# A change to a kernel

A Trainium2 kernel in raw Bass for eight cores. Each change is traced through the code before it is run; then its result is given, and at the end why.

## The inputs

From the reference program:

~~~python
kernel_name = 'mk_sandwich_d1_jaxref_4096_87aedc'
def setup_inputs(seed: int = 0):
    np.random.seed(seed)
    _w = jnp.asarray
    def _L0_attn_setup():
        import jax, jax.numpy as jnp
        import numpy as np
        BLOCK_H = 32
        BLOCK_W = 32
        N_FEAT = 4096
        K_FEAT = 4096
        key = jax.random.key(seed)
        k1, k2, k3 = jax.random.split(key, 3)
        data = jax.random.normal(k1, (4, 1024, K_FEAT), dtype=jnp.float32)
        weight = jax.random.normal(k2, (N_FEAT, K_FEAT), dtype=jnp.float32) * 0.02
        nb, kb = (N_FEAT // BLOCK_H, K_FEAT // BLOCK_W)
        block_pattern = jax.random.randint(k3, (nb, kb), 0, 2, dtype=jnp.int32)
        mask = jnp.repeat(jnp.repeat(block_pattern, BLOCK_H, axis=0), BLOCK_W, axis=1)
        return {'data': data, 'weight': weight, 'mask': mask}
    _L0_attn_in = _L0_attn_setup()
    def _L0_ffn_setup():
        import jax, jax.numpy as jnp
        import numpy as np
        N_EXPERTS = 28
        TOP_K = 2
        RANK = 8
        LORA_ALPHA = 16
        SCALING = LORA_ALPHA / RANK
        TEMP = 1.0
        key = jax.random.key(seed)
        ks = jax.random.split(key, 5)
        B, S, D_IN, D_OUT = (4, 2048, 4096, 4096)
        x = jax.random.normal(ks[0], (B, S, D_IN), dtype=jnp.float32)
        base_W = jax.random.normal(ks[1], (D_OUT, D_IN), dtype=jnp.float32) * (1.0 / np.sqrt(D_IN))
        gate_W = jax.random.normal(ks[2], (N_EXPERTS, D_IN), dtype=jnp.float32) * (1.0 / np.sqrt(D_IN))
        lora_A = jax.random.normal(ks[3], (N_EXPERTS, RANK, D_IN), dtype=jnp.float32) * (1.0 / np.sqrt(D_IN))
        lora_B = jax.random.normal(ks[4], (N_EXPERTS, D_OUT, RANK), dtype=jnp.float32) * 0.01
        return {'x': x, 'base_W': base_W, 'gate_W': gate_W, 'lora_A': lora_A, 'lora_B': lora_B}
    _L0_ffn_in = _L0_ffn_setup()
    _d = {
        "L0_attn_data": _L0_attn_in["data"],
        "L0_attn_weight": _L0_attn_in["weight"],
        "L0_attn_mask": _L0_attn_in["mask"],
        "L0_ffn_base_W": _L0_ffn_in["base_W"],
        "L0_ffn_gate_W": _L0_ffn_in["gate_W"],
        "L0_ffn_lora_A": _L0_ffn_in["lora_A"],
        "L0_ffn_lora_B": _L0_ffn_in["lora_B"],
    }
    _x0 = _d["L0_attn_data"]
    _d["L0_attn_data"] = jax.random.normal(jax.random.fold_in(jax.random.key(seed), 1), (1, 16384, 4096), dtype=_x0.dtype)
    del _x0
    return _d
~~~

## The kernel

This version passes the check below. Parts that the changes do not touch are left out, as marked.

~~~python
import numpy as np
import ml_dtypes
import concourse.bass as bass
import concourse.mybir as mybir
from concourse.bass_utils import run_bass_kernel_spmd
F32 = mybir.dt.float32
BF16 = mybir.dt.bfloat16
I32 = mybir.dt.int32
AF = mybir.ActivationFunctionType
ALU = mybir.AluOpType
AX = mybir.AxisListType
NEG_BIG = -1e30
EPS = 1e-5
RSQRT_SEED = 1597463007.0
D = 4096
T = 2048
NT = 16
KC = 32
SW = 512
NW = 256
# ... lines 21 to 23 left out
AGW = ER + NE
SCALING = 2.0
SLOT = 16 * SW
G0 = list(range(0, 8))
# ... lines 28 to 33 stand in the diff
        self.nw = nw
        self.col = col
        self.pieces = pieces
        self.tiles = tiles
# ... lines 38 to 49 stand in the diff
    for w, tiles in [(w, G0) for w in range(7)] + [(7, ALL)] + [
# ... lines 51 to 61 left out
JA, AG_ITEM, JB = jobs()
LAST_ITEM = JB[-2].pieces[1][0]
# ... lines 64 to 76 stand in the diff
            ages = {w: max(i for i in range(item) if slot_of[i] == w) for w in range(3)}
# ... lines 78 to 80 left out
    for item, where in enumerate(slot_of):
        same = [i for i in range(item) if slot_of[i] == where]
        out.append((where, same[-1] if same else None, len(same)))
# ... lines 84 to 116 stand in the diff
                yield "th", None, [t]
# ... lines 118 to 121 left out
    for job in JB[:8]:
        for sub in job.subs[:2]:
# ... lines 124 to 131 left out
    for sub in JB[7].subs[2:]:
        yield "tg", None, sub
        yield "b", JB[7], sub
    for job in JB[8:-2]:
        for sub in job.subs:
            yield "b", job, sub
    for job in JB[-2:]:
# ... lines 139 to 141 left out
        for job in JB[-2:]:
            yield "b", job, [t]
def narrow(job):
    return job.nw == NW
def direct(job):
    return job in JB[-2:]
class Count:
    def __init__(self):
        self.unit_free = []
# ... lines 151 to 155 left out
        self.rows_done = {}
# ... lines 157 to 163 stand in the diff
                self.rows_done[kind, tiles[0]] = ev
# ... lines 165 to 174 left out
            else:
                for t in tiles:
                    ev += 1
# ... lines 178 to 185 stand in the diff
                    self.mm_of[kind, job.n0, t] = m
                if tiles[-1] == job.tiles[-1]:
                    if len(job.pieces) == 2:
                        first += 1
                        self.item_free[job.pieces[0][0]] = ("ra", first)
# ... lines 191 to 201 stand in the diff
    ag = agf.reshape(KC, 128, AGW).transpose(1, 0, 2)
    lbf = np.zeros((256, D), dtype=f)
    lbf[:ER] = loraB.transpose(0, 2, 1).reshape(ER, D)
# ... lines 205 to 212 stand in the diff
                lb=c(lb, dtype=f).reshape(8, 128, 2 * SW),
                id=idm)
def build(nc, io):
    x_ap, xp_ap, y_ap = io["x"], io["xp"], io["y"]
    wtn, wtw, mk, bw = io["wtn"], io["wtw"], io["mk"], io["bw"]
    ag, lb, id_ap = io["ag"], io["lb"], io["id"]
    stg = {"a": nc.dram_tensor("stga", [NT, 128, D], BF16).ap(),
           "b": nc.dram_tensor("stgb", [NT, 128, D], BF16).ap()}
# ... lines 221 to 223 left out
    sb = lambda name, shape, dt: st_.enter_context(nc.sbuf_tensor(name, shape, dt))
    sem = lambda name: st_.enter_context(nc.semaphore(name))
# ... lines 226 to 255 stand in the diff
        return sst[:, off[name] + i:off[name] + i + n]
    def G(name, i=0, n=1):
        return gx[:, goff[name] + i:goff[name] + i + n]
    def slot(t):
        return xT[:, t * D:(t + 1) * D]
    def lhsT(t, k):
        return xT[:, t * D + k * 128:t * D + (k + 1) * 128]
    def slot3(t):
        return slot(t).rearrange("p (k z) -> p k z", k=KC, z=128)
    def wslot(item, n=SLOT):
        where = PLACE[item][0]
        if where == LAST_SLOT:
            return xT[:, 6 * D:8 * D]
# ... lines 269 to 287 stand in the diff
        b = n % NXR
        return misc[:, b * 2048:(b + 1) * 2048].bitcast(F32)
# ... lines 290 to 295 stand in the diff
    def lbt(j):
# ... lines 297 to 309 left out
    OUT = out_buffers()
    def fo(n):
# ... lines 312 to 321 stand in the diff
    s_x1w = pair("s_x1w"); c_tg = sem("c_tg")
    s_z = [sem(f"s_z{i}") for i in range(3)]
    s_fx = [sem(f"s_fx{i}") for i in range(3)]
    s_out = [sem(f"s_out{i}") for i in range(4)]
# ... lines 326 to 336 stand in the diff
            eng.wait_ge(free_sem[what], n)
# ... lines 338 to 342 left out
    NPIECE = 64
    with nc.Block() as block:
        @block.gpsimd
# ... lines 346 to 356 stand in the diff
                    g.wait_ge(c_mm, CNT.mm_of["b", JB[7].n0, G0[-1]])
                elif before is not None:
                    what, n = CNT.item_free[before]
                    g.wait_ge(free_sem[what], n)
# ... lines 361 to 371 stand in the diff
                    g.wait_ge(c_mm, CNT.jobs_out["b", before.n0,
                                                 before.tiles[-1]])
                else:
                    g.wait_ge(c_mr, NPIECE)
                g.dma_start(lbt(j), lb[JB[j].n0 // SW]).then_inc(s_lb[j % 2], 16)
            def b_piece(j, h):
                item = JB[j].pieces[h][0]
                weights(item, wslot(item), bw[JB[j].n0 // SW][h])
            def b_job(j):
# ... lines 381 to 416 stand in the diff
                a_piece(JA[j], 1)
# ... lines 418 to 431 left out
            b_piece(n - 1, 1)
# ... lines 433 to 449 stand in the diff
            def load_xr(t, c):
                n = t * 4 + c
# ... lines 452 to 457 stand in the diff
                                         c * 1024:(c + 1) * 1024]
# ... lines 459 to 502 left out
        def _(pe):
# ... lines 504 to 506 left out
            def bank(n):
                return ps[n % BANKS]
            def piece_ready(kind, item):
# ... lines 510 to 512 left out
                if kind == "a":
                    pe.wait_ge(c_wm, item + 1)
                else:
                    where, _, uses = PLACE[item]
                    pe.wait_ge(s_w[where], 16 * (uses + 1))
            def token_ready(kind, t):
# ... lines 519 to 525 stand in the diff
                for i, t in enumerate(tiles):
                    z8 = (t % 8) * 256
                    for c in range(2):
                        z = (c * 4 + i) * 128
                        ins = pe.transpose(
                            bank(n)[:].bitcast(BF16)[:, z:z + 128],
# ... lines 532 to 565 stand in the diff
                elif kind == "h":
# ... lines 567 to 575 left out
                    ins.then_inc(c_hs, 1)
                    u += 1
                else:
# ... lines 579 to 581 left out
                    for h, (item, k0, k1) in enumerate(job.pieces):
# ... lines 583 to 588 left out
                        for i, t in enumerate(tiles):
# ... lines 590 to 599 left out
                            if last and low:
                                wait_use(pe, s_lb, j)
                                if ("g", t) not in seen:
                                    seen.add(("g", t))
                                    pe.wait_ge(c_ev, CNT.rows_done["tg", t])
# ... lines 605 to 610 left out
                            if last:
                                ins.then_inc(c_mm, 1)
# ... lines 613 to 633 stand in the diff
                sc.wait_ge(c_ev, CNT.sub_done["b", t])
                for q in range(2):
                    n = 2 * t + q
                    b, uses = OUT[n]
                    if uses:
                        sc.wait_ge(s_out[b], 16 * uses)
# ... lines 640 to 648 stand in the diff
                if kind == "tg":
                    tg += 1
                    sc.wait_ge(c_tg, tg)
                    z = (tiles[0] % 8) * 128
                    sc.activation(
# ... lines 654 to 656 left out
                            "p (k z) -> p k z", k=2, z=512),
# ... lines 658 to 667 stand in the diff
                        sc.activation(slot(t)[:, q * 1024:(q + 1) * 1024],
                                      ps[u % BANKS][:].bitcast(BF16), AF.Copy
# ... lines 670 to 678 stand in the diff
                        sc.wait_ge(c_d, t // 4 + 1)
                        sc.activation(G("e", 0, 4), G("d", 0, 4), AF.Exp
                                      ).then_inc(c_e, 1)
                    u += 1
# ... lines 683 to 689 stand in the diff
                        if direct(job):
# ... lines 691 to 699 stand in the diff
                        sc.activation(p, p, AF.Square,
                                      accum_out=qcol[:, col:col + 1]
                                      ).then_inc(c_ev, 1)
                        ev += 1
                        u += 1
                        if direct(job):
# ... lines 706 to 708 left out
                                final(t - 1)
# ... lines 710 to 729 stand in the diff
            def vf(ins):
                ins.then_inc(c_v, 1)
                nv["n"] += 1
            def vw():
                v.wait_ge(c_v, nv["n"])
            def rsqrt(out, n):
                vw()
                vf(v.tensor_scalar(S("hv", 0, n), S("v1", 0, n), -0.5, None,
                                   ALU.mult))
                vf(v.tensor_scalar(out.bitcast(I32), S("v1", 0, n).bitcast(I32),
                                   -0.5, RSQRT_SEED, ALU.mult, ALU.add))
                for _ in range(3):
                    vw()
                    vf(v.tensor_tensor(S("t4", 0, n), out, out, ALU.mult))
                    vw()
                    vf(v.tensor_tensor(S("t4", 0, n), S("t4", 0, n),
                                       S("hv", 0, n), ALU.mult))
                    vw()
                    vf(v.scalar_tensor_tensor(out, S("t4", 0, n), 1.5, out,
# ... lines 749 to 758 stand in the diff
                                    AX.X, ALU.add).then_inc(c_mr, 1)
                v.wait_ge(c_mr, q0 + n)
                vf(v.tensor_scalar(bm[:, 2 * q0:2 * (q0 + n)],
                                   msum[:, 2 * q0:2 * (q0 + n)], 0.0, None,
                                   ALU.is_gt))
            def masked(job, h):
                item, k0, k1 = job.pieces[h]
                w3 = wslot(item).rearrange("p (k n) -> p k n", k=k1 - k0,
                                           n=job.nw)
# ... lines 768 to 775 stand in the diff
                        c = job.n0 // 32 + b
                        ins = v.tensor_scalar(w3[:, p0:p1, b * 32:(b + 1) * 32],
# ... lines 778 to 793 stand in the diff
                def cols(a):
                    return a[:, t0 * NCA:(t0 + n) * NCA].rearrange(
                        "p (t c) -> p t c", t=n, c=NCA)[:, :, 0:nc_]
                vf(v.tensor_reduce(S("asum", 0, n), cols(acol), AX.X, ALU.add))
                vf(v.tensor_reduce(S("qsum", 0, n), cols(qcol), AX.X, ALU.add))
                vw()
                vf(v.tensor_scalar(S("mu", 0, n), S("asum", 0, n), 1.0 / D,
                                   None, ALU.mult))
                vw()
                vf(v.tensor_tensor(S("t4", 0, n), S("mu", 0, n),
                                   S("mu", 0, n), ALU.mult))
                vw()
                vf(v.scalar_tensor_tensor(S("v1", 0, n), S("qsum", 0, n),
                                          1.0 / D, S("t4", 0, n), ALU.mult,
# ... lines 808 to 816 stand in the diff
                                              S("t4", 0, n), ALU.max, ALU.add))
                else:
                    vf(v.tensor_scalar(S("v1", 0, n), S("v1", 0, n), 0.0, EPS,
                                       ALU.max, ALU.add))
                rsqrt(S(rname, t0, n), n)
                vw()
                vf(v.scalar_tensor_tensor(S(mname, t0, n), S("mu", 0, n), -1.0,
                                          S(rname, t0, n), ALU.mult, ALU.mult))
                vw()
                return n
            def between(t):
# ... lines 828 to 831 left out
                for c in range(4):
# ... lines 833 to 838 left out
                    v.scalar_tensor_tensor(yc, yc, S("rA", t), xr(n), ALU.mult,
                                           ALU.add).then_inc(c_x1, 1)
# ... lines 841 to 847 left out
                vf(v.tensor_scalar(S("v1"), S("mv", 2 * (t % 2) + 1), EPS, None,
                                   ALU.add))
                rsqrt(S("r1", t % 2), 1)
                vw()
            def rows(t):
                wait_use(v, s_x1w, t)
# ... lines 854 to 868 stand in the diff
                    lg = S("lg", i * NE, NE)
                    v.wait_ge(c_hs, t + 1)
# ... lines 871 to 950 left out
            def last(t):
                v.wait_ge(s_fx[t % 3], 16 * (t // 3 + 1))
                for q in range(2):
                    n = 2 * t + q
                    v.wait_ge(c_fa, n - 15)
                    v.tensor_tensor(fo(n), fo(n),
                                    fx(t)[:, 2048 * q:2048 * (q + 1)],
# ... lines 958 to 1012 stand in the diff
# ... lines 1013 to 1029 left out
def kernel(L0_attn_data, L0_attn_weight, L0_attn_mask, L0_ffn_base_W,
           L0_ffn_gate_W, L0_ffn_lora_A, L0_ffn_lora_B):
    n_cores = 8
# ... lines 1033 to 1039 stand in the diff
        np.asarray(L0_ffn_base_W, dtype=np.float32),
        np.asarray(L0_ffn_gate_W, dtype=np.float32),
        np.asarray(L0_ffn_lora_A, dtype=np.float32),
        np.asarray(L0_ffn_lora_B, dtype=np.float32))
# ... lines 1044 to 1046 left out
    io["x"] = nc.dram_tensor("x", [T, D], F32, kind="ExternalInput").ap()
    io["xp"] = nc.dram_tensor("xp", [T, D], F32, kind="ExternalInput").ap()
    io["y"] = nc.dram_tensor("y", [T, D], F32, kind="ExternalOutput").ap()
    for nm, dt_ in (("wtn", F32), ("wtw", F32), ("mk", I32), ("bw", F32),
                    ("ag", F32), ("lb", F32), ("id", BF16)):
        io[nm] = nc.dram_tensor(nm, list(host[nm].shape), dt_,
# ... lines 1053 to 1063 left out
~~~

## The check

Each version is built for the chip and then run in the instruction-level simulator with its race detector on. The run must end, and the outputs must be finite and agree with the reference within bounds. A version can fail by a data race, a semaphore race, a deadlock, NaN or inf, wrong values, a read of memory that it has not written, or a refusal by the build. The simulator fills memory that was never written with NaN and refuses most reads of bytes that still belong to an earlier tile.

## Change 1, to the kernel above

~~~diff
--- before.py
+++ after.py
@@ -28,6 +28,7 @@
 G1 = list(range(8, 16))
 ALL = G0 + G1
 BANKS = 8
+NARROW = 4
 class Job:
     def __init__(self, n0, nw, col, pieces, tiles, sub=4):
         self.n0 = n0
@@ -38,12 +39,12 @@
         self.subs = [tiles[i:i + sub] for i in range(0, len(tiles), sub)]
 def jobs():
     a, b, n = [], [], 0
-    for j in range(2):
+    for j in range(NARROW):
         a.append(Job(j * NW, NW, j, [(n, 0, 32)], ALL))
         n += 1
-    for w, tiles in ((1, ALL), (2, ALL), (3, ALL), (4, G0), (5, G0), (6, G0),
+    for w, tiles in ((2, ALL), (3, ALL), (4, G0), (5, G0), (6, G0),
                      (7, ALL), (6, G1), (5, G1), (4, G1)):
-        a.append(Job(w * SW, SW, w + 1, [(n, 0, 16), (n + 1, 16, 32)], tiles))
+        a.append(Job(w * SW, SW, w + 2, [(n, 0, 16), (n + 1, 16, 32)], tiles))
         n += 2
     ag = [n]
     n += 1
@@ -64,13 +65,11 @@
 MISC_SLOT = 3
 LAST_SLOT = 4
 def places():
-    last_misc = JA[7].pieces[1][0]
+    last_misc = JA[8].pieces[1][0]
     slot_of = []
     for item in range(LAST_ITEM):
-        if item < 2:
-            slot_of.append(item)
-        elif item < last_misc:
-            slot_of.append([MISC_SLOT, 2, 0, 1][(item - 2) % 4])
+        if item < last_misc:
+            slot_of.append([0, 1, 2, MISC_SLOT][item % 4])
         elif item == last_misc:
             slot_of.append(MISC_SLOT)
         else:
@@ -84,33 +83,32 @@
     return out, last_misc
 PLACE, LAST_MISC = places()
 PACE = {2: (7, 11), 3: (7, 15), 4: (6, 11), 5: (6, 15), 6: (5, 11), 7: (5, 15)}
-NCA = 9
+NCA = 10
 NCB = 8
-WARM_TO = 5
-WARM = 16
-SHARED = 7
-AHEAD = 8
-BACKLOG = {7: [0, 1, 2, 3], 9: [4, 5, 6, 7], 11: [8, 9], 13: [10, 11],
-           15: [12, 13, 14, 15]}
+FIRST = """s0 0.0 s1 s2 1.0 s3 2.0 3.0 0.1 1.1 2.1 s4 3.1 s5 4.0 s6 4.1 s7 5.0
+5.1 6.0 6.1 7.0 7.1 0.2 1.2 2.2 s8 3.2 4.2 s9 5.2 s10 6.2 7.2 s11 8.0 8.1 s12
+9.0 9.1 s13 10.0 10.1 s14 11.0 11.1 s15 12.0 8.2 13.0 9.2 14.0 10.2 15.0 12.1
+13.1 14.1 15.1 11.2 12.2 13.2 14.2 15.2""".split()
 BEHIND = ({2: [0], 3: [1], 4: [2], 5: [3, 4], 6: [5], 7: [6, 7]},
           {3: [8], 4: [9], 5: [10], 6: [11, 12], 7: [13], 8: [14], 9: [15]})
 def steps():
-    done = 1
-    yield "tp", None, [0]
-    for t in range(NT):
-        while done < NT and done <= t + (1 if t < 4 else 2):
-            yield "tp", None, [done]
-            done += 1
-        yield "a", JA[0], [t]
-        for e in BACKLOG.get(t, []):
-            yield "a", JA[1], [e]
-    for job in JA[2:8]:
-        for sub in job.subs:
+    for word in FIRST:
+        if word[0] == "s":
+            yield "sm", None, [int(word[1:])]
+        else:
+            t, c = word.split(".")
+            yield "a", JA[int(c)], [int(t)]
+    for sub in JA[3].subs:
+        yield "a", JA[3], sub
+    for job in JA[4:9]:
+        for i, sub in enumerate(job.subs):
             yield "a", job, sub
-    for sub in JA[8].subs[:2]:
-        yield "a", JA[8], sub
+            if job in JA[4:6] and i % 2:
+                yield "vs", None, [4 * (2 * JA.index(job) - 8 + i // 2)]
+    for sub in JA[9].subs[:2]:
+        yield "a", JA[9], sub
     n = 0
-    for job in JA[8:]:
+    for job in JA[9:]:
         for sub in job.subs[-2:]:
             yield "a", job, sub
             for t in BEHIND[0].get(n, []):
@@ -157,7 +155,11 @@
         self.mm_of = {}
         ev = hu = m = first = st = 0
         for kind, job, tiles in steps():
-            if kind in ("tp", "th"):
+            if kind == "sm":
+                self.unit_free.append(("r0", tiles[0] + 1))
+            elif kind == "vs":
+                self.unit_free.append(("v0", tiles[0] // 4 + 1))
+            elif kind == "th":
                 for _ in range(4):
                     ev += 1
                     self.unit_free.append(("ev", ev))
@@ -178,8 +180,7 @@
                     m += 1
                     self.unit_free.append(("ev", ev))
                     self.out_of[kind, job.n0, t] = ev
-                    if not narrow(job) or m % 2:
-                        st += 1
+                    st += 1
                     if not direct(job):
                         self.store_of[kind, t] = st - 1
                     self.sub_done[kind, t] = ev
@@ -191,11 +192,22 @@
                     self.item_free[job.pieces[-1][0]] = ("mm", m)
                     self.jobs_out[kind, job.n0, tiles[-1]] = m
 CNT = Count()
+def units_of(what):
+    out, n = {}, 0
+    for kind, job, tiles in steps():
+        if kind == what:
+            out[tiles[0]] = n
+        n += (4 if kind == "th" else
+              1 if kind in ("tg", "sm", "vs") else len(tiles))
+    return out
+SUM_UNIT = units_of("sm")
+VAR_UNIT = units_of("vs")
 def host_layouts(W, mask, baseW, gateW, loraA, loraB):
     f = np.float32
     wp = W.reshape(8, SW, 128, 32).transpose(0, 2, 3, 1)
-    wtn = np.stack([wp[0][:, :, j * NW:(j + 1) * NW] for j in range(2)])
-    wtw = wp[1:].reshape(7, 128, 2, 16, SW).transpose(0, 2, 1, 3, 4)
+    wtn = np.stack([wp[j // 2][:, :, j % 2 * NW:(j % 2 + 1) * NW]
+                    for j in range(NARROW)])
+    wtw = wp[2:].reshape(6, 128, 2, 16, SW).transpose(0, 2, 1, 3, 4)
     mk = mask.reshape(8, 16, 32, 128, 32).transpose(0, 3, 1, 2, 4)
     bw = baseW.reshape(8, SW, 2, 16, 128).transpose(0, 2, 4, 3, 1)
     agf = np.concatenate([loraA.reshape(ER, D).T, gateW.T], axis=1)
@@ -205,8 +217,8 @@
     lb = lbf.reshape(2, 128, 8, SW).transpose(2, 1, 0, 3)
     idm = np.asarray(np.eye(128).astype(ml_dtypes.bfloat16))
     c = np.ascontiguousarray
-    return dict(wtn=c(wtn, dtype=f).reshape(2, 128, 32 * NW),
-                wtw=c(wtw, dtype=f).reshape(7, 2, 128, 16 * SW),
+    return dict(wtn=c(wtn, dtype=f).reshape(NARROW, 128, 32 * NW),
+                wtw=c(wtw, dtype=f).reshape(6, 2, 128, 16 * SW),
                 mk=c(mk, dtype=np.int32).reshape(8, 128, 16 * 1024),
                 bw=c(bw, dtype=f).reshape(8, 2, 128, 16 * SW),
                 ag=c(ag, dtype=f).reshape(128, KC * AGW),
@@ -226,30 +238,33 @@
     pair = lambda n: [sem(n + "0"), sem(n + "1")]
     xT = sb("xT", [128, NT * D], BF16)
     ring = sb("ring", [128, 3 * SLOT], BF16)
-    misc = sb("misc", [128, 12288], BF16)
+    misc = sb("misc", [128, 16384], BF16)
     evs = sb("evs", [128, 2 * 1024], BF16)
-    reg = sb("reg", [128, 4096], BF16)
+    reg = misc[:, 12288:16384]
+    ones = sb("ones", [128, 128], BF16)
+    sqp = sb("sqp", [128, 4 * 128], F32)
+    sqt = sb("sqt", [128, 128], F32)
     ident = sb("ident", [128, 128], BF16)
     acol = sb("acol", [128, NT * NCA], F32)
     qcol = sb("qcol", [128, NT * NCA], F32)
     bm = sb("bm", [128, 128], F32)
     msum = sb("msum", [128, 128], F32)
     bst = sb("bst", [128, 48], F32)
-    sst = sb("sst", [128, 600], F32)
+    sst = sb("sst", [128, 560], F32)
     ps = [st_.enter_context(nc.psum_tensor(f"ps{i}", [128, 512], F32))
           for i in range(BANKS)]
     off = {}
     cur = 0
-    for name, n in (("mv", 4), ("v1", 4), ("hv", 4), ("t4", 4), ("mv0", 2 * NT),
-                    ("nm0", NT), ("asum", 4), ("qsum", 4), ("mu", 4),
+    for name, n in (("mv", 4), ("v1", 4), ("hv", 4), ("t4", 4), ("v0", NT),
+                    ("one", 1), ("asum", 4), ("qsum", 4), ("mu", 4),
                     ("rA", NT), ("mrA", NT), ("r1", 2), ("fr", 1), ("rB", NT),
                     ("mrB", NT), ("lg", 4 * NE), ("m8", 32), ("i1", 8),
                     ("i2", 8), ("z1", NE), ("z2", NE), ("k1", 4 * NE),
                     ("k2", 4 * NE)):
         off[name] = cur
         cur += n
-    assert cur <= 600
-    gx = sb("gx", [128, 64], F32)
+    assert cur <= 560
+    gx = sb("gx", [128, 36], F32)
     goff = {"d": 0, "e": 4, "o": 8, "p1": 12, "p2": 16, "t": 20, "c1": 24,
             "c2": 28, "t3": 32}
     def S(name, i=0, n=1):
@@ -269,19 +284,16 @@
         if where == MISC_SLOT:
             return misc[:, 0:n]
         return ring[:, where * SLOT:where * SLOT + n]
-    XSET = [0, 1, 2] * 4 + [0, 1, 0, 1]
+    XSET = [0, 1, 2, 3, 0, 1, 2, 3, 0, 1, 2, 4, 0, 2, 4, 0]
     def xprev(t):
         same = [e for e in range(t) if XSET[e] == XSET[t]]
         return same[-1] if same else None
     def xuse(t):
         return sum(XSET[e] == XSET[t] for e in range(t))
-    LAST_IN_MISC = max(t for t in range(NT) if XSET[t] == 0)
-    LAST_IN_RING = max(t for t in range(NT) if XSET[t] == 1)
-    assert LAST_IN_MISC == 14 and LAST_IN_RING == 15
     def xf(t):
-        return (misc[:, 0:8192], ring[:, 2 * SLOT:3 * SLOT], xT[:, 12 * D:14 * D])[XSET[t]].bitcast(F32)
-    def xn(t):
-        return (misc[:, 8192:12288], slot(15), slot(14))[XSET[t]]
+        return (misc[:, 0:8192], xT[:, 12 * D:14 * D], xT[:, 14 * D:16 * D],
+                ring[:, 2 * SLOT:3 * SLOT], misc[:, 8192:16384])[XSET[t]].bitcast(F32)
+    sqb = misc[:, 8192:12288].bitcast(F32)
     NXR = 5
     hfb = misc[:, 10240:12288]
     def xr(n):
@@ -290,6 +302,8 @@
     def mpiece(q):
         if q < 8:
             return xT[:, 8 * D + q * 2048:8 * D + (q + 1) * 2048]
+        if q < 16:
+            return misc[:, 8192 + (q % 4) * 2048:8192 + (q % 4 + 1) * 2048]
         return reg[:, (q % 2) * 2048:(q % 2 + 1) * 2048]
     def hbt(g):
         return reg[:, 0:2048] if g == 0 else misc[:, 0:2048]
@@ -312,10 +326,11 @@
         b = OUT[n][0]
         z = misc[:, 2048 + 4096 * b:2048 + 4096 * (b + 1)] if b < 2 else slot(n // 2)
         return z.bitcast(F32)
-    s_w = [sem(f"s_w{i}") for i in range(5)]; s_wa = sem("s_wa")
+    s_w = [sem(f"s_w{i}") for i in range(5)]
+    s_na = [sem(f"s_na{i}") for i in range(NARROW)]
     s_m = pair("s_m"); s_lb = pair("s_lb")
-    s_x = [sem(f"s_x{i}") for i in range(3)]
-    s_me = [sem(f"s_me{i}") for i in range(8)]
+    s_x = [sem(f"s_x{i}") for i in range(5)]
+    s_me = [sem(f"s_me{i}") for i in range(16)]
     s_st = [sem(f"s_st{i}") for i in range(4)]; s_id = sem("s_id")
     s_y = [sem(f"s_y{i}") for i in range(2)]
     s_xr = [sem(f"s_xr{i}") for i in range(NXR)]
@@ -326,11 +341,13 @@
     c_fr = sem("c_fr"); c_fa = sem("c_fa")
     c_tp = sem("c_tp"); c_mm = sem("c_mm"); c_hs = sem("c_hs")
     c_ra = sem("c_ra"); c_ev = sem("c_ev"); c_hu = sem("c_hu")
-    c_xn = sem("c_xn"); c_xq = sem("c_xq"); c_r0 = sem("c_r0"); c_mr = sem("c_mr")
+    c_xc = sem("c_xc"); c_sm = sem("c_sm"); c_r0 = sem("c_r0"); c_mr = sem("c_mr")
+    c_on = sem("c_on"); c_sq = sem("c_sq"); c_sr = sem("c_sr"); c_vs = sem("c_vs")
+    c_v0 = sem("c_v0"); c_sa = sem("c_sa")
     c_wm = sem("c_wm"); c_v = sem("c_v"); c_x1 = sem("c_x1")
     c_h = sem("c_h"); c_d = sem("c_d")
     c_e = sem("c_e"); c_y = sem("c_y")
-    free_sem = {"ev": c_ev, "hu": c_hu, "hs": c_hs, "ra": c_ra, "mm": c_mm}
+    free_sem = {"r0": c_r0, "v0": c_v0, "ev": c_ev, "hu": c_hu, "hs": c_hs, "ra": c_ra, "mm": c_mm}
     def wait_bank(eng, u):
         if u >= BANKS:
             what, n = CNT.unit_free[u - BANKS]
@@ -346,11 +363,32 @@
         def _(g):
             def mask_of(q0, n):
                 for q in range(q0, q0 + n):
-                    if q >= 10:
-                        g.wait_ge(c_mr, q - 1)
+                    if q == 12:
+                        g.wait_ge(c_r0, max(t for t in range(NT) if XSET[t] == 4) + 1)
+                    if q >= 16:
+                        g.wait_ge(c_mr, max(q - 1, 16))
                     g.dma_start(mpiece(q), mk[q // 8][:, (q % 8) * 2048:
                                                       (q % 8 + 1) * 2048]
-                                ).then_inc(s_me[q] if q < 8 else s_m[q % 2], 16)
+                                ).then_inc(s_me[q] if q < 16 else s_m[q % 2], 16)
+            def token_rows(t):
+                if xprev(t) is not None:
+                    g.wait_ge(c_r0, xprev(t) + 1)
+                elif XSET[t] == 4:
+                    g.wait_ge(c_mr, 12)
+                g.dma_start(xf(t), xp_ap[t * 128:(t + 1) * 128, :]
+                            ).then_inc(s_x[XSET[t]], 16)
+            def columns(c):
+                item = JA[c].pieces[0][0]
+                where, _, uses = PLACE[item]
+                w = wslot(item)
+                if c == 2:
+                    g.wait_ge(c_r0, max(t for t in range(NT) if XSET[t] == 3) + 1)
+                if c == 3:
+                    g.wait_ge(c_r0, max(t for t in range(NT) if XSET[t] == 0) + 1)
+                g.dma_start(w[:, 0:SLOT // 2], wtn[c][:, 0:SLOT // 2]
+                            ).then_inc(s_na[c], 16)
+                g.dma_start(w[:, SLOT // 2:SLOT], wtn[c][:, SLOT // 2:SLOT]
+                            ).then_inc(s_w[where], 16)
             def weights(item, dst, src):
                 where, before, _ = PLACE[item]
                 if item == LAST_ITEM:
@@ -361,11 +399,7 @@
                 g.dma_start(dst, src).then_inc(s_w[where], 16)
             def a_piece(job, h):
                 item = job.pieces[h][0]
-                if job.nw == NW:
-                    src = wtn[job.n0 // NW]
-                else:
-                    src = wtw[job.n0 // SW - 1][h]
-                weights(item, wslot(item), src)
+                weights(item, wslot(item), wtw[job.n0 // SW - 2][h])
             def low_rank(j):
                 if j >= 2:
                     before = JB[j - 2]
@@ -381,36 +415,28 @@
                 low_rank(j)
                 b_piece(j, 0)
                 b_piece(j, 1)
-            def normalised(t):
-                g.wait_ge(c_r0, t + 1)
-                g.wait_ge(c_tp, 4 * (xprev(t) + 1))
-                g.tensor_scalar(xn(t)[:, 2048:4096], xf(t)[:, 2048:4096],
-                                S("nm0", t), None, ALU.add).then_inc(c_xq, 1)
+            token_rows(0)
             mask_of(0, 4)
-            g.dma_start(ring[:, 0:SLOT // 2], wtn[0][:, 0:SLOT // 2]).then_inc(s_wa, 16)
-            g.dma_start(ring[:, SLOT // 2:SLOT], wtn[0][:, SLOT // 2:SLOT]
-                        ).then_inc(s_w[0], 16)
-            for t in range(NT):
-                if t == 3:
-                    mask_of(4, 4)
-                    a_piece(JA[1], 0)
-                if t >= SHARED:
-                    normalised(t)
-                if t == 4:
-                    mask_of(8, 2)
-                if t in (8, 10, 12):
-                    mask_of(t + 2, 2)
-                if t == LAST_IN_MISC:
-                    g.wait_ge(c_xn, LAST_IN_MISC + 1)
-                    g.wait_ge(c_xq, LAST_IN_MISC + 1 - SHARED)
-                    a_piece(JA[2], 0)
-            g.wait_ge(c_xn, LAST_IN_RING + 1)
-            g.wait_ge(c_xq, LAST_IN_RING + 1 - SHARED)
-            a_piece(JA[2], 1)
+            columns(0)
+            for t in range(1, 4):
+                token_rows(t)
+            mask_of(4, 4)
+            columns(1)
+            for t in range(4, 8):
+                token_rows(t)
+            mask_of(8, 4)
+            columns(2)
+            for t in range(8, NT):
+                token_rows(t)
+            mask_of(12, 4)
+            columns(3)
             mask_of(16, 8)
-            a_piece(JA[3], 0)
-            made = 24
-            for j in range(3, len(JA)):
+            a_piece(JA[4], 0)
+            a_piece(JA[4], 1)
+            mask_of(24, 8)
+            a_piece(JA[5], 0)
+            made = 32
+            for j in range(5, len(JA)):
                 if made < NPIECE:
                     mask_of(made, 8)
                     made += 8
@@ -433,17 +459,6 @@
         @block.sync
         def _(sy):
             sy.dma_start(ident[:], id_ap).then_inc(s_id, 16)
-            for t in range(NT):
-                if xprev(t) is not None:
-                    sy.wait_ge(c_xn, xprev(t) + 1)
-                    if xprev(t) >= SHARED:
-                        sy.wait_ge(c_xq, xprev(t) + 1 - SHARED)
-                if t == 1:
-                    sy.wait_ge(s_me[2], 16)
-                if t == 2:
-                    sy.wait_ge(s_w[0], 16)
-                sy.dma_start(xf(t), xp_ap[t * 128:(t + 1) * 128, :]
-                             ).then_inc(s_x[XSET[t]], 16)
             def load_y(t):
                 wait_store(sy, CNT.store_of["a", t])
                 sy.dma_start(slot(t), stg["a"][t]).then_inc(s_y[t % 2], 16)
@@ -452,6 +467,8 @@
                 if n == 0:
                     what, m = CNT.item_free[LAST_MISC]
                     sy.wait_ge(free_sem[what], m)
+                if n == 4:
+                    sy.wait_ge(c_sr, 2 * NT)
                 if n >= NXR:
                     sy.wait_ge(c_x1, n - NXR + 1)
                 sy.dma_start(xr(n), x_ap[t * 128:(t + 1) * 128,
@@ -519,7 +536,10 @@
                 if (kind, t) in seen:
                     return
                 seen.add((kind, t))
-                pe.wait_ge(c_ev, CNT.rows_done["tp" if kind == "a" else "th", t])
+                if kind == "a":
+                    pe.wait_ge(c_r0, t + 1)
+                else:
+                    pe.wait_ge(c_ev, CNT.rows_done["th", t])
             def turn_gated(n, tiles):
                 pe.wait_ge(c_hu, tiles[-1] + 1)
                 wait_bank(pe, n)
@@ -532,34 +552,42 @@
                             hfb[:, z8 + c * 128:z8 + (c + 1) * 128],
                             ident[:])
                 ins.then_inc(c_tg, 1)
-            def warm(n):
-                wait_bank(pe, n)
-                for k in range(WARM):
-                    pe.matmul(bank(n)[:], lhsT(0, k), slot(0)[:, 0:512],
-                              start=True, stop=True)
             gated = None
             for kind, job, tiles in steps():
                 if kind == "tg":
                     gated = (u, tiles)
                     u += 1
-                elif kind in ("tp", "th"):
+                elif kind == "sm":
                     t = tiles[0]
-                    if kind == "tp":
-                        if t == 0:
-                            pe.wait_ge(s_id, 16)
-                        pe.wait_ge(c_xn, t + 1)
-                        rows = xn(t)
-                    else:
-                        pe.wait_ge(c_h, t + 1)
-                        rows = slot(t)
+                    if t == 0:
+                        pe.wait_ge(c_on, 2)
+                    pe.wait_ge(c_xc, t + 1)
+                    wait_bank(pe, u)
+                    for k in range(KC):
+                        ins = pe.matmul(bank(u)[:, 0:128], ones[:], lhsT(t, k),
+                                        start=(k == 0), stop=(k == KC - 1))
+                    ins.then_inc(c_sm, 1)
+                    u += 1
+                elif kind == "vs":
+                    pe.wait_ge(c_sa, tiles[0] + 4)
+                    wait_bank(pe, u)
+                    for i in range(4):
+                        ins = pe.matmul(bank(u)[:, i:i + 1],
+                                        sqp[:, i * 128:(i + 1) * 128], S("one"),
+                                        start=True, stop=True)
+                    ins.then_inc(c_vs, 1)
+                    u += 1
+                elif kind == "th":
+                    t = tiles[0]
+                    if t == 0:
+                        pe.wait_ge(s_id, 16)
+                    pe.wait_ge(c_h, t + 1)
                     for q in range(4):
                         wait_bank(pe, u)
-                        if kind == "tp" and q == 2 and t >= SHARED:
-                            pe.wait_ge(c_xq, t + 1 - SHARED)
                         for k in range(8):
                             ins = pe.transpose(
                                 bank(u)[:].bitcast(BF16)[:, k * 128:(k + 1) * 128],
-                                rows[:, (8 * q + k) * 128:(8 * q + k + 1) * 128],
+                                slot(t)[:, (8 * q + k) * 128:(8 * q + k + 1) * 128],
                                 ident[:])
                         ins.then_inc(c_tp, 1)
                         u += 1
@@ -613,21 +641,30 @@
                             elif tiles[-1] == job.tiles[-1] and t == tiles[-1]:
                                 ins.then_inc(c_ra, 1)
                     u += len(tiles)
-                    if job is JA[0] and tiles[0] <= WARM_TO:
-                        warm(u)
         @block.scalar
         def _(sc):
             u = 0
             tp = 0
             m = 0
             ev = 0
-            def normalised(t):
-                sc.wait_ge(c_r0, t + 1)
-                if xprev(t) is not None:
-                    sc.wait_ge(c_tp, 4 * (xprev(t) + 1))
-                n = 2048 if t >= SHARED else D
-                sc.activation(xn(t)[:, 0:n], xf(t)[:, 0:n], AF.Identity,
-                              bias=S("nm0", t)).then_inc(c_xn, 1)
+            def rounded(t):
+                sc.wait_ge(s_x[XSET[t]], 16 * (xuse(t) + 1))
+                if t == 8:
+                    sc.wait_ge(c_mr, 8)
+                if t == 12:
+                    sc.wait_ge(c_r0, max(e for e in range(NT) if XSET[e] == 1) + 1)
+                if t == 14:
+                    sc.wait_ge(c_r0, max(e for e in range(NT) if XSET[e] == 2) + 1)
+                sc.activation(slot(t), xf(t), AF.Copy).then_inc(c_xc, 1)
+            def squares(n):
+                t, h = n // 2, n % 2
+                sc.wait_ge(c_r0, NT)
+                if n == 0:
+                    sc.wait_ge(c_mr, 16)
+                else:
+                    sc.wait_ge(c_sr, n)
+                sc.activation(sqb, slot(t)[:, 2048 * h:2048 * (h + 1)], AF.Square
+                              ).then_inc(c_sq, 1)
             def final(t):
                 sc.wait_ge(c_fr, t - 7)
                 sc.wait_ge(s_z[t % 3], 16 * (t // 3 + 1))
@@ -640,9 +677,7 @@
                     sc.activation(fo(n), fz(t)[:, 2048 * q:2048 * (q + 1)],
                                   AF.Identity, bias=S("mrB", t),
                                   scale=S("rB", t)).then_inc(c_fa, 1)
-            def ahead(t):
-                return min(t + 1 if t < AHEAD else t + 2, NT - 1)
-            normalised(0)
+            rounded(0)
             tg = 0
             d = 0
             for kind, job, tiles in steps():
@@ -658,10 +693,14 @@
                         AF.Copy).then_inc(c_ev, 1)
                     ev += 1
                     u += 1
-                elif kind in ("tp", "th"):
+                elif kind == "sm":
+                    if tiles[0] + 1 < NT:
+                        rounded(tiles[0] + 1)
+                    u += 1
+                elif kind == "vs":
+                    u += 1
+                elif kind == "th":
                     t = tiles[0]
-                    if kind == "tp" and 8 <= t < 12:
-                        sc.wait_ge(c_mr, 2 * (t - 7))
                     for q in range(4):
                         tp += 1
                         sc.wait_ge(c_tp, tp)
@@ -670,9 +709,6 @@
                                       ).then_inc(c_ev, 1)
                         ev += 1
                         u += 1
-                    if kind == "tp":
-                        for e in range(ahead(t - 1) + 1, ahead(t) + 1):
-                            normalised(e)
                 elif kind == "h":
                     t = tiles[0]
                     if t % 4 == 3:
@@ -683,7 +719,6 @@
                 else:
                     for t in tiles:
                         col = t * NCA + job.col
-                        half = m % 2 if narrow(job) else 0
                         m += 1
                         sc.wait_ge(c_mm, m)
                         p = ps[u % BANKS][:, 0:job.nw]
@@ -691,9 +726,9 @@
                             sc.wait_ge(c_y, 2 * (t - 2))
                             out = fz(t)[:, job.n0:job.n0 + job.nw]
                         else:
-                            if half == 0 and d >= 4:
+                            if d >= 4:
                                 sc.wait_ge(s_st[d % 4], 16 * (d // 4))
-                            e0 = (d % 4) * SW + half * NW
+                            e0 = (d % 4) * SW
                             out = evs[:, e0:e0 + job.nw]
                         sc.activation(out, p, AF.Copy,
                                       accum_out=acol[:, col:col + 1])
@@ -710,20 +745,15 @@
                             if job is JB[-1] and t == G1[-1]:
                                 final(t)
                             continue
-                        if narrow(job) and half == 0:
-                            first = t
-                            continue
-                        if narrow(job):
-                            src = evs[:, e0 - NW:e0 + NW].rearrange(
-                                "p (a n) -> p a n", a=2, n=NW)
-                            dst = stg[kind][first:t + 1, :,
-                                            job.n0:job.n0 + NW].transpose([1, 0, 2])
-                        else:
-                            src = evs[:, e0:e0 + SW]
-                            dst = stg[kind][t][:, job.n0:job.n0 + SW]
+                        src = evs[:, e0:e0 + job.nw]
+                        dst = stg[kind][t][:, job.n0:job.n0 + job.nw]
                         sc.wait_ge(c_ev, ev)
                         sc.dma_start(dst, src).then_inc(s_st[d % 4], 16)
                         d += 1
+                        if job in JA[4:6] and (t // 4) % 2 == 0:
+                            e = 16 * (JA.index(job) - 4) + 8 * (t // 8) + 2 * (t % 4)
+                            squares(e)
+                            squares(e + 1)
         @block.vector
         def _(v):
             nv = {"n": 0}
@@ -749,10 +779,10 @@
                                               ALU.add, ALU.mult))
             def mask_of(q0, n):
                 for q in range(q0, q0 + n):
-                    if q < 8:
+                    if q < 16:
                         v.wait_ge(s_me[q], 16)
                     else:
-                        v.wait_ge(s_m[q % 2], 16 * (q // 2 - 3))
+                        v.wait_ge(s_m[q % 2], 16 * (q // 2 - 7))
                     v.tensor_reduce(msum[:, 2 * q:2 * q + 2],
                                     mpiece(q).rearrange("p (b z) -> p b z",
                                                         b=2, z=1024),
@@ -768,8 +798,8 @@
                 where, _, uses = PLACE[item]
                 vw()
                 parts = [(0, k1 - k0, s_w[where], 16 * (uses + 1))]
-                if item == 0:
-                    parts = [(0, 16, s_wa, 16), (16, 32, s_w[0], 16)]
+                if narrow(job):
+                    parts = [(0, 16, s_na[item], 16), (16, 32, s_w[where], 16)]
                 for p0, p1, signal, value in parts:
                     v.wait_ge(signal, value)
                     for b in range(job.nw // 32):
@@ -778,16 +808,31 @@
                                               w3[:, p0:p1, b * 32:(b + 1) * 32],
                                               bm[:, c:c + 1], None, ALU.mult)
                 ins.then_inc(c_wm, 1)
-            def token_stats(t):
-                v.wait_ge(s_x[XSET[t]], 16 * (xuse(t) + 1))
-                for c in range(8):
-                    vf(v.bn_stats(bst[:, 6 * c:6 * c + 6],
-                                  xf(t)[:, 512 * c:512 * (c + 1)]))
-                vw()
-                vf(v.bn_aggr(S("mv0", 2 * t, 2), bst[:]))
-                vw()
-                v.tensor_scalar(S("nm0", t), S("mv0", 2 * t), -1.0, None,
-                                ALU.mult).then_inc(c_r0, 1)
+            def centred(t):
+                v.wait_ge(c_sm, t + 1)
+                v.scalar_tensor_tensor(
+                    slot3(t), ps[SUM_UNIT[t] % BANKS][:, 0:128].unsqueeze(1
+                                                       ).to_broadcast([128, KC, 128]),
+                    -1.0 / D, xf(t).rearrange("p (k z) -> p k z", k=KC, z=128),
+                    ALU.mult, ALU.add).then_inc(c_r0, 1)
+            def square_sums(g4):
+                for n in range(8 * g4, 8 * g4 + 8):
+                    i, h = (n // 2) % 4, n % 2
+                    if n % 8 == 0 and g4:
+                        v.wait_ge(c_vs, g4)
+                    v.wait_ge(c_sq, n + 1)
+                    sums = sqp[:, i * 128:(i + 1) * 128]
+                    v.tensor_reduce(sqt[:] if h else sums,
+                                    sqb.rearrange("p (k z) -> p z k", k=16, z=128),
+                                    AX.X, ALU.add).then_inc(c_sr, 1)
+                    if h:
+                        v.wait_ge(c_sr, n + 1)
+                        v.tensor_tensor(sums, sums, sqt[:], ALU.add).then_inc(c_sa, 1)
+                        v.wait_ge(c_sa, n // 2 + 1)
+            def first_var(g4):
+                v.wait_ge(c_vs, g4 + 1)
+                v.tensor_scalar(S("v0", 4 * g4, 4), ps[VAR_UNIT[4 * g4] % BANKS][:, 0:4],
+                                1.0 / D, None, ALU.mult).then_inc(c_v0, 1)
             def out_stats(kind, tiles, nc_, rname, mname):
                 v.wait_ge(c_ev, CNT.sub_done[kind, tiles[-1]])
                 t0, n = tiles[0], len(tiles)
@@ -808,9 +853,8 @@
                                           ALU.subtract))
                 vw()
                 if kind == "a":
-                    var0 = S("mv0", 2 * t0, 2 * n).rearrange(
-                        "p (t c) -> p t c", t=n, c=2)[:, :, 1:2]
-                    vf(v.tensor_scalar(S("t4", 0, n).unsqueeze(2), var0, EPS,
+                    v.wait_ge(c_v0, 4)
+                    vf(v.tensor_scalar(S("t4", 0, n), S("v0", t0, n), EPS,
                                        EPS * EPS, ALU.mult, ALU.add))
                     vw()
                     vf(v.scalar_tensor_tensor(S("v1", 0, n), S("v1", 0, n), 0.0,
@@ -854,15 +898,7 @@
                 v.tensor_scalar(slot(t), slot(t), S("mv", 2 * (t % 2)),
                                 S("r1", t % 2), ALU.subtract,
                                 ALU.mult).then_inc(c_h, 1)
-            def unit_of_h():
-                out, n = {}, 0
-                for kind, job, tiles in steps():
-                    if kind == "h":
-                        out[tiles[0]] = n
-                    n += (4 if kind in ("tp", "th") else
-                          1 if kind == "tg" else len(tiles))
-                return out
-            hu = unit_of_h()
+            hu = units_of("h")
             def gates(tiles):
                 for i, t in enumerate(tiles):
                     p = ps[hu[t] % BANKS]
@@ -958,55 +994,72 @@
                                     ALU.add).then_inc(c_y, 1)
             vf(v.memset(S("i1", 0, 8), NEG_BIG))
             vf(v.memset(S("i2", 0, 8), NEG_BIG))
-            token_stats(0)
-            mask_of(0, 4)
-            token_stats(1)
+            v.memset(ones[:], 1.0).then_inc(c_on, 1)
+            v.memset(S("one"), 1.0).then_inc(c_on, 1)
+            mask_of(0, 1)
+            centred(0)
+            mask_of(1, 3)
             masked(JA[0], 0)
-            token_stats(2)
+            centred(1)
+            centred(2)
             mask_of(4, 2)
-            token_stats(3)
-            mask_of(6, 1)
-            token_stats(4)
-            mask_of(7, 1)
-            token_stats(5)
-            token_stats(6)
+            centred(3)
+            mask_of(6, 2)
             masked(JA[1], 0)
-            for t in range(7, NT):
-                token_stats(t)
-                if t in (8, 10, 12, 14):
-                    mask_of(t, 2)
+            for t in range(4, 7):
+                centred(t)
+            mask_of(8, 4)
+            centred(7)
             masked(JA[2], 0)
-            masked(JA[2], 1)
+            for t in range(8, NT):
+                centred(t)
+            mask_of(12, 4)
+            masked(JA[3], 0)
             mask_of(16, 8)
-            masked(JA[3], 0)
+            masked(JA[4], 0)
+            masked(JA[4], 1)
             mask_of(24, 8)
-            made = 32
-            for j in range(3, 8):
-                masked(JA[j], 1)
-                masked(JA[j + 1], 0)
-                if made < NPIECE:
-                    mask_of(made, 8)
-                    made += 8
+            masked(JA[5], 0)
+            square_sums(0)
+            masked(JA[5], 1)
+            first_var(0)
+            square_sums(1)
+            mask_of(32, 8)
+            first_var(1)
+            masked(JA[6], 0)
+            masked(JA[6], 1)
+            square_sums(2)
+            mask_of(40, 8)
+            first_var(2)
+            square_sums(3)
+            mask_of(48, 8)
+            first_var(3)
+            masked(JA[7], 0)
+            masked(JA[7], 1)
+            mask_of(56, 8)
+            masked(JA[8], 0)
             masked(JA[8], 1)
             masked(JA[9], 0)
+            masked(JA[9], 1)
+            masked(JA[10], 0)
             between(0)
             between(1)
             rows(0)
-            masked(JA[9], 1)
+            masked(JA[10], 1)
             between(2)
             rows(1)
-            masked(JA[10], 0)
+            masked(JA[11], 0)
             between(3)
             rows(2)
             between(4)
             rows(3)
-            masked(JA[10], 1)
-            masked(JA[11], 0)
+            masked(JA[11], 1)
+            masked(JA[12], 0)
             between(5)
             rows(4)
             between(6)
             rows(5)
-            masked(JA[11], 1)
+            masked(JA[12], 1)
             between(7)
             rows(6)
             rows(7)
@@ -1033,7 +1086,7 @@
     x = np.ascontiguousarray(
         np.asarray(L0_attn_data, dtype=np.float32).reshape(-1, D))
     xp = np.ascontiguousarray(
-        x.reshape(-1, 128, 32).transpose(0, 2, 1)).reshape(-1, D)
+        x.reshape(-1, 128, 128, 32).transpose(0, 2, 3, 1)).reshape(-1, D)
     host = host_layouts(
         np.asarray(L0_attn_weight, dtype=np.float32),
         np.asarray(L0_attn_mask, dtype=np.int32),
~~~

### Trace

1. Hunks in order.
 - Constants, `jobs`, `places`: four narrow jobs, wide jobs from w=2, items re-slotted `[0,1,2,MISC][item % 4]`.
 - `steps`, `Count`, `units_of`: transposes give way to "sm" and "vs" units, freed by `c_r0` and `c_v0`.
 - Host layouts: `wtn`, `wtw`; later `xp` becomes feature-major.
 - SBUF: `misc` grows and holds `reg`; `ones`, `sqp`, `sqt`, `sqb` are new; `XSET`, `xf`, `mpiece` move; new semaphores.
 - gpsimd: token loads, `columns`, `mask_of` and the piece order are rewritten.
 - sync: token loads leave; `load_xr` gains a wait on `c_sr`.
 - PE: sum and variance matmuls. ACT: `rounded`, `squares`. DVE: `centred`, `square_sums`, `first_var` and a new order.

2. Job numbers. JA[0..3] are items 0 to 3; JA[4] (w=2) is items 4,5; JA[5] (w=3) is 6,7; JA[8] is 12,13, so `last_misc` is 13. The total of 22 items is as before. Item 7 goes to `[..][7 % 4]`, the MISC slot, whose earlier tenant is item 3. Columns run 0 to 3, then w+2 = 4 to 9, which fits NCA = 10.

3. Does `FIRST` cover each pair once? Columns 0, 1 and 2 each list tokens 0 to 15, and s0 to s15 appear in order. Units: s0=0, 0.0=1, s4=11, s7=17. Unit 17 reuses the bank of unit 9 (1.1), freed by an ACT eviction earlier in ACT's order. This closes.

4. Space. Named tensors: xT 131072, ring 49152, misc 32768 and evs 4096 make 217088. Then ones 256, sqp 2048, sqt 512, ident 256, acol and qcol 1280, bm and msum 1024, bst 192, sst 2240, gx 144 make 7952. The sum is 225040 B; the same list before was 222368 B. Lines 221 to 223 and the reserved amount are not printed, so no refusal follows. `cur` ends at 552, under 560.

5. Could a token load overwrite a live buffer? Set 0 (misc 0:8192) holds t=0,4,8,12,15; `g.wait_ge(c_r0, xprev(t) + 1)` gives 13 for t=15. Set 4 first serves t=11 and waits `c_mr >= 12`, past mask pieces 8 to 11 in the same bytes. `rounded(8)` waits `c_mr >= 8` before slots 8 to 11; `rounded(12)` waits `c_r0 >= 10`, after t=9, the last of set 1; `rounded(14)` waits for 14, after t=13. `columns(2)` waits for 8 and `columns(3)` for 16. All are covered.

6. Is the mean right? `xp` is [tile, p, k, token], feature p*32+k, which matches `wp`. `ones` summed over 32 chunks leaves every partition the token sum; `centred` applies -1/D with one PSUM input, which is legal on VectorE. Each `ones`/`one` memset raises `c_on`, and PE waits for 2.

7. Does the early stream stall? At s7 ACT runs `rounded(8)`, which needs token 8. That load follows `columns(2)`, waiting `c_r0 >= 8`, met by `centred(7)` after PE's s7. PE's s7 needs `rounded(7)`, done at s6. No cycle there. At s13 `rounded(14)` needs `centred(13)`, fed by PE's own s13, and `rounded(13)` has run already. Good.

8. Squares. JA[4] evictions at t=0..3 give n=0..7, t=8..11 give 8..15, and JA[5] gives 16..31. `squares(n)` waits `c_sr >= n` and the reducer waits `c_sq >= n + 1`, so the single `sqb` alternates. `squares(1)` needs DVE to reach `square_sums(0)`, which comes after `masked(JA[5], 0)`. Item 6 waits for JA[2]'s matmuls, finished in `FIRST`. That part proceeds.

9. Is the order of pieces and masks on gpsimd matched on DVE? gpsimd issues `mask_of(16, 8)`, `a_piece(JA[4], 0)`, `a_piece(JA[4], 1)`, `mask_of(24, 8)`, `a_piece(JA[5], 0)`, `made = 32`. The loop at j=5 then runs `mask_of(made, 8)`, and only after it the printed `a_piece(JA[j], 1)`, item 7. DVE issues `mask_of(24, 8)`, `masked(JA[5], 0)`, `square_sums(0)`, `masked(JA[5], 1)`, `first_var(0)`, `square_sums(1)`, and only then `mask_of(32, 8)`. The orders of item 7 and pieces 32 to 39 are opposite.

10. Can gpsimd get through pieces 32 to 39 alone? The wait is `g.wait_ge(c_mr, max(q - 1, 16))`. q=32 needs 31 and q=33 needs 32; both are met, as DVE has reduced pieces 0 to 31 and `c_mr` stands at 32. q=34 needs 33. Only DVE's reduction of piece 32 gives that, inside its `mask_of(32, 8)`. gpsimd stops before q=34 and never issues item 7.

11. Can DVE get past `masked(JA[5], 1)`? It waits `s_w[3]` for 16 * (uses + 1); item 3 used that slot once, so 32. `columns(3)` gave 16 through the second half of item 3 (its first half went to `s_na[3]`). The other 16 come only from item 7's load. DVE stays here and cannot raise `c_mr`. The Trainium skill's page on debugging hangs names an unsatisfiable set of semaphore waits as a usual cause.

12. Does the older order share this? There gpsimd issued pieces 24 to 31 before item `JA[3]` half 1, and DVE ran `mask_of(24, 8)` before `masked(JA[3], 1)`; later rounds matched too. The cycle is new.

13. Remaining places. The xr buffer at 8192 overlaps `sqb` and waits `c_sr >= 32`. `sqp` is rewritten only after `c_vs >= g4`. Both close.

14. Weighing. The early stream is ordered, and no certain fault stands before the stall. gpsimd waiting for `c_mr >= 33` and DVE waiting for `s_w[3] >= 32` hold each other on every schedule, with PE and ACT then starving. The forecast is a hang in the middle of the first matmul phase.

Verdict before the run: it deadlocks (chance of passing: 3 in 100).

### Result

The version deadlocked.

~~~text
DeadlockException: Deadlock detected!
simulate(): machine quiescent with 5 timeline(s) still parked — deadlock:
  Core 0: DVE waits for PL, PL waits for DVE.
  Core 0: DVE is stuck at I-14768 (EventSemaphore, just before kernel.py:807): s_w3 (Sem103) is 16 and must be >= 32. PL I-156 (DMACopy, kernel.py:399) would add 16, but comes 13 instructions after I-143, where PL is stuck; 2 more instructions would add to it.
  Core 0: PL is stuck at I-143 (EventSemaphore, just before kernel.py:370): c_mr (Sem170) is 32 and must be >= 33. DVE I-14817 (TensorReduce, kernel.py:786) would add 1, but comes 49 instructions after I-14768, where DVE is stuck; 31 more instructions would add to it.
  Core 0: SP is stuck at I-330 (EventSemaphore, just after kernel.py:461): s_st1 (Sem135) is 288 and must be >= 480. ACT I-12974 (DMACopy, kernel.py:751) would add 16, but comes 7 instructions after I-12967, where ACT is stuck; 49 more instructions would add to it.
  Core 0: PE is stuck at I-3880 (EventSemaphore, just before kernel.py:623): c_v0 (Sem175) is 0 and must be >= 1. DVE I-14786 (TensorScalarPtr, kernel.py:834) would add 1, but comes 18 instructions after I-14768, where DVE is stuck; 3 more instructions would add to it.
  Core 0: ACT is stuck at I-12967 (EventSemaphore, just before kernel.py:666): c_sr (Sem173) is 8 and must be >= 9. DVE I-14789 (TensorReduce, kernel.py:825) would add 1, but comes 21 instructions after I-14768, where DVE is stuck; 23 more instructions would add to it.
~~~

## Trying a fix

Steps 9 to 11 found this: PL at `c_mr` 32 of 33 is the wait before piece 34, DVE at `s_w3` 16 of 32 lacks item 7. The same slip follows with `mask_of(40, 8)` behind `masked(JA[6], 1)`. Both mask rounds move ahead, as gpsimd issues them.

~~~diff
--- before.py
+++ after.py
@@ -1022,13 +1022,13 @@
             masked(JA[5], 0)
             square_sums(0)
+            mask_of(32, 8)
             masked(JA[5], 1)
             first_var(0)
             square_sums(1)
-            mask_of(32, 8)
             first_var(1)
             masked(JA[6], 0)
+            mask_of(40, 8)
             masked(JA[6], 1)
             square_sums(2)
-            mask_of(40, 8)
             first_var(2)
             square_sums(3)
~~~

Each mask round is now reduced before DVE asks for a weight piece queued behind it. Rounds 48 and 56 already precede items 11 and 13. The variance waits stay ordered: `first_var(0)` frees the bank that ends JA[4], and items 8 and 9 follow. No buffer or count changes. The remaining risk is a later race, a value error or an SBUF refusal that the stall hid; the first two were never exercised beyond JA[4]. Chance of passing: 77 in 100.

The patched version passed the check.

The run confirms that the two moves together let every stream finish and that the outputs pass; it tests neither move alone, nor a chip. The patch cures the fault. Item 7 and item 9 are now masked only after one more mask round. Swapping the mask block and `a_piece(JA[j], 1)` in the gpsimd loop would also put item 7 ahead of pieces 32 to 39 and item 9 ahead of 40 to 47. That swap was not run, and the rest of that loop is left out of the print. The forecast's "SBUF refusal that the stall hid" is false: the failing version had already been built and was running. Its "never exercised beyond JA[4]" is slightly too wide: DVE had already masked item 6, the first half of JA[5], when it stopped.

## Why change 1 failed

The rule comes from the code: of two in-order streams, neither may wait for work that the other issues only after waiting for this stream's own later progress. Before the change, the DVE loop reduced each mask round between `masked(JA[j + 1], 0)` and the next job's second half, as gpsimd issued them. A chip would hang too (not run), since these are executed waits.

The trace in hindsight. Steps 9 to 11 decided it, and their counts hold.

Step 11 has one loose phrase: "The other 16 come only from item 7's load". Items 11 and 13 also load into slot 3, but they lie behind item 7 on gpsimd, so the cycle stands.

Step 12's "later rounds matched too" rests partly on left-out gpsimd lines after `a_piece(JA[j], 1)`. The trace missed that the failing version repeats the inversion at pieces 40 to 47, where q=42 would need 41 against 40. The patched version moves both rounds, so its pass does not show that second stall by itself.

The first run bears out steps 7 and 8 up to the stall: `c_sr` had reached 8.

To carry over. When a change reorders a consumer's calls by hand while the producer still issues loads in a loop, write both orders side by side and check that each producer wait on consumer progress is met before the consumer needs a later load.
